# A change to a kernel

A Trainium2 kernel in Tile for eight cores. Each change is traced through the code before it is run; then its result is given, and at the end why.

## The inputs

From the reference program:

~~~python
kernel_name = 'mk_audio_tower_d1_tok_audfeat2048_r4_aa2db9'
~~~

The reference program's inputs, by name, type and shape, before any split over the cores:

~~~text
x: bfloat16 [64, 750, 1]
L0_tok_W: bfloat16 [512, 128]
L0_tok_b: bfloat16 [512]
L0_attn_Wq: bfloat16 [512, 512]
L0_attn_Wk: bfloat16 [512, 512]
L0_attn_Wv: bfloat16 [512, 512]
L0_attn_Wo: bfloat16 [512, 512]
L0_ffn_w_gate_up: bfloat16 [4096, 512]
L0_ffn_w_down: bfloat16 [512, 2048]
~~~

## The kernel

This version passes the check below.

~~~python
import math
import ml_dtypes
import numpy as np
import concourse.bass as bass
from concourse import mybir
from concourse.libnrt import get_dma_mask_from_physical, logical_to_physical_core_id
BF = mybir.dt.bfloat16
F32 = mybir.dt.float32
ACTF = mybir.ActivationFunctionType
ALU = mybir.AluOpType
AX = mybir.AxisListType
ET = mybir.EngineType
NB, NT, D, H, DH = 8, 10, 512, 16, 32
TOK = NB * NT
SR = 104
def input_shard_spec():
    return {
        "x": (("core_a", "core_b", "hbm"), None, None),
        "L0_ffn_w_down": (None, ("core_b", "hbm")),
    }
class Cols:
    def __init__(self):
        self.n, self.parts = 0, []
    def add(self, a):
        full = np.zeros((128, a.shape[1]), np.float32)
        full[: a.shape[0]] = a
        self.parts.append(full)
        s = slice(self.n, self.n + a.shape[1])
        self.n += a.shape[1]
        return s
    def data(self):
        return np.concatenate(self.parts, 1)
def _tables():
    inv = 1.0 / 10000.0 ** (np.arange(0, DH, 2, dtype=np.float64) / DH)
    ang = np.arange(NT, dtype=np.float64)[:, None] * inv[None, :]
    cos = np.concatenate([np.cos(ang), np.cos(ang)], 1).T
    sin = np.concatenate([np.sin(ang), -np.sin(ang)], 1).T
    sc = 1.0 / math.sqrt(DH)
    row_h = np.full(128, -1)
    row_q = np.zeros(128, int)
    for hh in range(2):
        for h in range(4):
            for q in range(NT):
                row_h[hh * 64 + h * NT + q] = hh * 4 + h
                row_q[hh * 64 + h * NT + q] = q
    k = np.arange(NT)
    f, b, s = Cols(), Cols(), Cols()
    C = {}
    C["ropeq"] = f.add(np.tile(np.concatenate([cos, sin], 1) * sc, (4, 1)))
    C["ropek"] = f.add(np.tile(np.concatenate([cos, sin], 1), (4, 1)))
    C["same"] = b.add(((row_h[:SR, None] == row_h[None, :SR]) & (row_h[:SR, None] >= 0)).astype(float))
    C["tieb"] = s.add(np.tile(-4e-6 * k, NB)[None, :])
    sel = np.zeros((NT, SR))
    for p in range(SR):
        if row_h[p] >= 0:
            sel[row_q[p], p] = 1.0
    C["sel"] = s.add(sel)
    caus = np.where(k[None, :] <= np.arange(NT)[:, None], 0.0, -1e30)
    C["caus"] = s.add(np.tile(caus, (1, NB)))
    near = np.abs(np.arange(NT)[:, None] - k[None, :]) <= 1
    C["apart"] = s.add(
        np.concatenate([np.tile(np.where(near == w, caus, -1e30), (1, NB)) for w in (True, False)], 1)
    )
    bm = np.zeros((TOK, TOK))
    for p in range(TOK):
        bm[p, p // NT * NT : p // NT * NT + NT] = 1.0
    C["bmask"] = b.add(bm)
    return C, f.data(), b.data()[:SR], s.data()[:NT]
def kernel(tc, ins, outs):
    with (
        tc.sbuf_pool(name="sb", bufs=1) as sb,
        tc.psum_pool(name="ps", bufs=1) as ps,
        tc.manual_schedule(engines={ET.PE, ET.Activation, ET.DVE, ET.Pool, ET.SP}),
    ):
        _body(tc, ins, outs, sb, ps)
def _body(tc, ins, outs, sb, ps):
    nc = tc.nc
    G = [list(range(8))]
    QN = 4
    NI = 2048 // QN // 128
    NP = QN - 1
    SH = TOK // 2
    C, fnp, bnp, snp = _tables()
    ftab_d = nc.inline_tensor(fnp, name="ftab")
    stab_d = nc.inline_tensor(snp.astype(ml_dtypes.bfloat16), name="stab")
    btab_d = nc.inline_tensor(bnp.astype(ml_dtypes.bfloat16), name="btab")
    pat = sb.tile([TOK, 128], BF, name="pat")
    xa = ins["x"][:, :, :]
    zeros = sb.tile([128, 512], BF, name="zeros")
    nc.vector.memset(zeros[:], 0.0)
    bcol = sb.tile([128, 4], BF, name="bcol")
    nc.scalar.dma_start(out=bcol[:], in_=ins["L0_tok_b"][:].rearrange("(c p) -> p c", p=128))
    nc.gpsimd.dma_start(out=pat[:], in_=bass.AP(xa.tensor, 0, [[750, NB], [64, NT], [1, 128]]))
    identt = sb.tile([128, 128], BF, name="identt")
    nc.gpsimd.memset(identt[:], 0.0)
    nc.gpsimd.affine_select(
        out=identt[:], in_=identt[:], compare_op=ALU.not_equal, fill=1.0, base=0, pattern=[[-1, 128]], channel_multiplier=1
    )
    ident = identt[:]
    ftab = sb.tile([128, fnp.shape[1]], F32, name="ftab_s")
    nc.gpsimd.dma_start(out=ftab[:], in_=ftab_d[:, :])
    def load_T(name, src):
        rows, cols = src.shape
        t = sb.tile([128, cols // 128, rows], BF, name=name)
        nc.sync.dma_start_transpose(out=t[:], in_=src)
        return t
    def load(name, src):
        t = sb.tile([128, src.shape[0] // 128, src.shape[1]], BF, name=name)
        nc.scalar.dma_start(out=t[:], in_=src.rearrange("(r p) i -> p r i", p=128))
        return t
    wtok = load_T("wtok", ins["L0_tok_W"][:, :])
    wq1n = load("wq1n", ins["L0_attn_Wq"][256:512, :])
    wq = [load_T("wq0", ins["L0_attn_Wq"][0:256, :]), sb.tile([128, 4, 256], BF, name="wq1")]
    wk = [load_T(f"wk{a}", ins["L0_attn_Wk"][a * 256 : a * 256 + 256, :]) for a in range(2)]
    won = sb.tile([128, 4, D], BF, name="won")
    for r in range(2):
        nc.sync.dma_start(
            out=won[:, 2 * r : 2 * r + 2],
            in_=ins["L0_attn_Wo"][256 * r : 256 * r + 256, :].rearrange("(r p) i -> p r i", p=128),
        )
    wv = load_T("wv", ins["L0_attn_Wv"][:, :])
    wgu = ins["L0_ffn_w_gate_up"]
    wg = sb.tile([128, 4, NI * 128], BF, name="wg")
    wu = sb.tile([128, 4, NI * 128], BF, name="wu")
    wdn = sb.tile([128, 4, NI * 128], BF, name="wdn")
    wdr = ins["L0_ffn_w_down"][:, :].rearrange("(r p) i -> p r i", p=128)
    def load_wd(hf):
        nc.sync.dma_start(out=wdn[:, 2 * hf : 2 * hf + 2], in_=wdr[:, 2 * hf : 2 * hf + 2])
    for arm in tc.SwitchCoreId([ET.SP], n=256):
        g0 = arm.logical % QN * (NI * 128)
        load_wd(0)
        load_wd(1)
        nc.sync.dma_start_transpose(out=wg[:], in_=wgu[g0 : g0 + NI * 128, :])
        nc.sync.dma_start_transpose(out=wu[:], in_=wgu[2048 + g0 : 2048 + g0 + NI * 128, :])
    ones = sb.tile([128, 128], BF, name="ones")
    nc.vector.memset(ones[:], 1.0)
    eps = sb.tile([128, 1], F32, name="eps")
    nc.vector.memset(eps[:], 1e-5)
    c80 = sb.tile([128, 1], F32, name="c80")
    nc.vector.memset(c80[:], 80.0)
    neg1 = sb.tile([128, NB], F32, name="neg1")
    nc.vector.memset(neg1[:], -1.0)
    tiny = sb.tile([1, 2], F32, name="tiny")
    nc.vector.memset(tiny[:], 0.0)
    nc.scalar.preload_act_table_set("natural_log_exp_and_others")
    negd = sb.tile([128, 1], BF, name="negd")
    nc.vector.memset(negd[:], -1.0 / D)
    qb = [sb.tile([128, 2, NB, 4, NT], BF, name=f"qb{a}") for a in range(2)]
    every = sb.tile([SH, 2, 2, 8, 256], BF, name="every")
    for a in range(2):
        nc.gpsimd.memset(qb[a][:], 0.0)
    stab = sb.tile([NT, snp.shape[1]], BF, name="stab_s")
    nc.gpsimd.dma_start(out=stab[:], in_=stab_d[:, :])
    btab = sb.tile([SR, bnp.shape[1]], BF, name="btab_s")
    bmask = btab[0:TOK, C["bmask"]]
    tieb = stab[0:1, C["tieb"]]
    xp = sb.tile([128, NP, 4, TOK], BF, name="xp")
    rsp = sb.tile([128, NP, TOK], F32, name="rsp")
    yp = sb.tile([NP * SH, 2, 2, 256], BF, name="yp")
    sel3 = sb.tile([NP * SH, SH], BF, name="sel3")
    nc.gpsimd.tensor_tensor(sel3[:], ident[0 : NP * SH, 0:SH], ident[0 : NP * SH, SH : 2 * SH], ALU.add)
    nc.gpsimd.tensor_tensor(sel3[:], sel3[:], ident[0 : NP * SH, 2 * SH : 3 * SH], ALU.add)
    nc.gpsimd.dma_start(out=btab[:], in_=btab_d[:, :])
    def acc4(name):
        return ps.tile([128, 2, 2, TOK], F32, name=name, tag="mm", bufs=4)
    r0 = ps.tile([TOK, D], F32, name="r0", tag="r", bufs=1)
    def warm(n, cols=320):
        for _ in range(n):
            nc.tensor.matmul(r0[:, 0:cols], lhsT=zeros[:, 0:TOK], rhs=zeros[:, 0:cols], start=True, stop=True)
    wqt = [ps.tile([128, 2, 256], BF, name=f"wqt{i}", tag="mm", bufs=4) for i in range(2)]
    qa, ka = [acc4("q0"), acc4("q1")], [acc4("k0"), acc4("k1")]
    warm(9)
    pt_ps = ps.tile([128, TOK], BF, name="pt_ps", tag="sm", bufs=2)
    nc.tensor.transpose(pt_ps[:], pat[:], ident[0:TOK, 0:TOK])
    warm(1)
    ws = [sb.tile([128, 1], F32, name=f"ws{i}") for i in range(2)]
    wjunk = sb.tile([128, 256], BF, name="wjunk")
    nc.scalar.activation(wjunk[:], wtok[:, 0, 0:256], ACTF.Copy, accum_out=ws[0][:])
    nc.vector.tensor_reduce(out=ws[1][:], in_=wtok[:, 0, 256:512], axis=AX.X, op=ALU.add)
    pT = sb.tile([128, TOK], BF, name="pT")
    nc.scalar.copy(pT[:], pt_ps[:])
    wneg = sb.tile([128, 128], BF, name="wneg")
    nc.vector.scalar_tensor_tensor(
        wneg[:], ws[0][:].broadcast_to([128, 128]), ws[1][:], negd[:].broadcast_to([128, 128]), ALU.add, ALU.mult
    )
    bs_ps = ps.tile([128, 4], F32, name="bs_ps", tag="sm", bufs=2)
    nc.tensor.matmul(bs_ps[:], lhsT=ones[:], rhs=bcol[:], start=True, stop=True)
    bs = sb.tile([128, 1], F32, name="bs")
    nc.vector.tensor_reduce(out=bs[:], in_=bs_ps[:], axis=AX.X, op=ALU.add)
    bcc = sb.tile([128, 4], F32, name="bcc")
    nc.vector.scalar_tensor_tensor(bcc[:], bs[:].broadcast_to([128, 4]), -1.0 / D, bcol[:], ALU.mult, ALU.add)
    def token_T(accs, stop):
        for m in range(4):
            nc.tensor.matmul(
                accs[m // 2][:, m % 2, :],
                lhsT=wtok[:, 0, m * 128 : (m + 1) * 128],
                rhs=pT[:],
                start=(m % 2 == 0),
                stop=False,
                skip_group_check=True,
            )
        for acc in accs:
            nc.tensor.matmul(
                acc[:],
                lhsT=wneg[:],
                rhs=pT[:].unsqueeze(1).broadcast_to([128, 2, TOK]),
                start=False,
                stop=stop,
                skip_group_check=True,
            )
    def rstd(sq, name):
        ss = ps.tile([128, TOK], F32, name=name + "_ss", tag="sm", bufs=2)
        for c in range(4):
            nc.tensor.matmul(ss[:], lhsT=ones[:], rhs=sq[:, c, :], start=(c == 0), stop=(c == 3))
        lv = sb.tile([128, TOK], F32, name=name + "_lv")
        nc.scalar.activation(lv[:], ss[:], ACTF.Ln, scale=1.0 / D, bias=eps[:])
        rs = sb.tile([128, TOK], F32, name=name + "_rs")
        nc.scalar.activation(rs[:], lv[:], ACTF.Exp, scale=-0.5)
        return rs, lv
    hT = [ps.tile([128, 2, TOK], F32, name=f"hT{i}", tag=("h", "sm")[i], bufs=(1, 2)[i]) for i in range(2)]
    token_T(hT, True)
    sq1 = sb.tile([128, 4, TOK], BF, name="sq1")
    xT = sb.tile([128, 4, TOK], BF, name="xT")
    vcopy, scopy = nc.vector.tensor_copy, nc.scalar.copy
    for i in range(2):
        s_ = slice(2 * i, 2 * i + 2)
        nc.vector.tensor_tensor(
            xT[:, s_], hT[i][:], bcc[:, s_].unsqueeze(2).broadcast_to([128, 2, TOK]), ALU.add
        )
    nc.scalar.activation(sq1[:, 0:2], xT[:, 0:2], ACTF.Square)
    nc.vector.tensor_tensor(sq1[:, 2:4], xT[:, 2:4], xT[:, 2:4], ALU.mult)
    for i in range(2):
        for c in range(2):
            for r in range(2):
                n = 2 * i + c
                nc.tensor.transpose(
                    wqt[i][:, c, r * 128 : (r + 1) * 128], wq1n[:, r, n * 128 : (n + 1) * 128], ident
                )
    scopy(wq[1][:, 0:2], wqt[0][:])
    rs1, _ = rstd(sq1, "l1")
    perm = sb.tile([128, 128], BF, name="perm")
    for h in range(2):
        nc.gpsimd.tensor_copy(
            perm[:].rearrange("p (h t d) -> p h t d", t=2, d=16)[:, :, h, :],
            ident.rearrange("p (h t d) -> p h t d", t=2, d=16)[:, :, 1 - h, :],
        )
    def proj(acc, w):
        for m in range(2):
            for c in range(4):
                nc.tensor.matmul(
                    acc[:, 0, m, :], lhsT=w[:, c, m * 128 : m * 128 + 128], rhs=xT[:, c, :], start=(c == 0), stop=(c == 3)
                )
    def rope_tab(eng, tab):
        t = sb.tile([128, 2, NB, NT], F32, name=tab + "_t")
        eng.tensor_tensor(
            t[:],
            ftab[:, C[tab]].rearrange("p (i q) -> p i q", i=2).unsqueeze(2).broadcast_to([128, 2, NB, NT]),
            rs1[:].rearrange("p (b q) -> p b q", b=NB).unsqueeze(1).broadcast_to([128, 2, NB, NT]),
            ALU.mult,
        )
        return t[:].rearrange("p i b q -> p i (b q)").unsqueeze(2).broadcast_to([128, 2, 2, TOK])
    def rope_mul(src, tb, name, eng=nc.vector):
        t = sb.tile([128, 2, 2, TOK], BF, name=name)
        eng.tensor_tensor(t[:], src.unsqueeze(1).broadcast_to([128, 2, 2, TOK]), tb, ALU.mult)
        return t
    def rope_add(acc, t, ps_=slice(0, 128)):
        for i, l_ in enumerate((ident, perm[:])):
            nc.tensor.matmul(acc, lhsT=l_[:, ps_], rhs=t[:, i], start=(i == 0), stop=(i == 1))
    def spread(a, src, copy, gs_):
        for g in gs_:
            gs = slice(32 * g, 32 * g + 32)
            copy(
                qb[a][gs].rearrange("p m b h q -> p (m b) h q")[:, :, g, :],
                src[gs].rearrange("p m (b q) -> p (m b) q", q=NT),
            )
    kT = [sb.tile([128, 2, NB, NT], BF, name=f"kT{a}") for a in range(2)]
    def keys(a, copy):
        copy(kT[a][:].rearrange("p m b q -> p m (b q)"), ka[a][:, 1])
    proj(qa[0], wq[0])
    vcopy(wq[1][:, 2:4], wqt[1][:])
    ropeq = rope_tab(nc.vector, "ropeq")
    ropek = rope_tab(nc.vector, "ropek")
    t0 = rope_mul(qa[0][:, 0], ropeq, "qt0")
    proj(qa[1], wq[1])
    q1s = sb.tile([128, 2, TOK], F32, name="q1s")
    scopy(q1s[:], qa[1][:, 0])
    t1 = rope_mul(q1s[:], ropeq, "qt1", nc.gpsimd)
    proj(ka[0], wk[0])
    proj(ka[1], wk[1])
    rope_add(qa[0][:, 1], t0)
    spread(0, qa[0][:, 1], scopy, range(4))
    t = rope_mul(ka[0][:, 0], ropek, "kt0")
    q1b = ps.tile([128, 2, TOK], F32, name="q1b", tag="h", bufs=1)
    rope_add(ka[0][:, 1], t)
    rope_add(qa[1][0:96, 1], t1, slice(0, 96))
    rope_add(q1b[96:128], t1, slice(96, 128))
    t = rope_mul(ka[1][:, 0], ropek, "kt1")
    keys(0, vcopy)
    spread(1, qa[1][:, 1], scopy, (0, 1, 2))
    spread(1, q1b[:], vcopy, (3,))
    rc1 = sb.tile([TOK, 1], F32, name="rc1")
    nc.scalar.dma_start(out=rc1[:], in_=rs1[0:1, :])
    sel = stab[0:NT, C["sel"]]
    caus = stab[0:NT, C["caus"]]
    bd = sb.tile([128, 4, 128], BF, name="bd")
    bneg = sb.tile([1, 1], F32, name="bneg")
    nc.gpsimd.tensor_scalar(bneg[:], bs[0:1, :], -1.0 / D, None, ALU.mult)
    same = sb.tile([SR, SR], F32, name="same")
    nc.gpsimd.tensor_copy(same[:], btab[0:SR, C["same"]])
    nc.gpsimd.tensor_tensor(
        bd[:],
        ident.unsqueeze(1).broadcast_to([128, 4, 128]),
        bcc[:].unsqueeze(2).broadcast_to([128, 4, 128]),
        ALU.mult,
    )
    scs = [ps.tile([SR, NB, NT], F32, name=f"sc{a}", tag="sm", bufs=2) for a in range(2)]
    for a in range(2):
        nc.tensor.matmul(
            scs[a][:].rearrange("p b k -> p (b k)"), lhsT=sel, rhs=caus, start=True, stop=False, skip_group_check=True
        )
    apart = [ps.tile([SR, 2, NB, NT], F32, name=f"xn{a}", tag="mm", bufs=4) for a in range(2)]
    for a in range(2):
        nc.tensor.matmul(
            apart[a][:].rearrange("p t b k -> p (t b k)"),
            lhsT=sel,
            rhs=stab[0:NT, C["apart"]],
            start=True,
            stop=False,
            skip_group_check=True,
        )
    nident = sb.tile([128, 128], BF, name="nident")
    nc.gpsimd.tensor_scalar(nident[:], ident, -1.0, None, ALU.mult)
    rope_add(ka[1][:, 1], t)
    keys(1, vcopy)
    def scores(a):
        for m in range(2):
            for b in range(NB):
                nc.tensor.matmul(
                    scs[a][m * 64 : m * 64 + 40, b, :],
                    lhsT=qb[a][:, m, b].rearrange("p h q -> p (h q)"),
                    rhs=kT[a][:, m, b, :],
                    start=False,
                    stop=(m == 1 and b == NB - 1),
                    skip_group_check=True,
                )
    def scores_apart(a):
        for m in range(2):
            for b in range(NB):
                nc.tensor.matmul(
                    apart[a][m * 64 : m * 64 + 40, :, b, :],
                    lhsT=qb[a][:, m, b].rearrange("p h q -> p (h q)"),
                    rhs=kT[a][:, m, b, :].unsqueeze(1).broadcast_to([128, 2, NT]),
                    start=False,
                    stop=(m == 1 and b == NB - 1),
                    skip_group_check=True,
                )
    scores(0)
    scores_apart(0)
    woc = sb.tile([128, 4, D], BF, name="woc")
    wt = []
    wmp = ps.tile([128, 4], F32, name="wmp", tag="h", bufs=1)
    def wo_turn(c, rs_=range(4)):
        if rs_[0] == 0:
            wt.append(ps.tile([128, D], BF, name=f"wt{c}", tag="mm", bufs=4))
        for r in rs_:
            nc.tensor.transpose(wt[c][:, r * 128 : (r + 1) * 128], won[:, r, c * 128 : (c + 1) * 128], ident)
    scores(1)
    scores_apart(1)
    wo_turn(0)
    wo_turn(1)
    for c in range(4):
        for r in range(4):
            nc.tensor.matmul(
                wmp[:, c : c + 1], lhsT=won[:, r, c * 128 : (c + 1) * 128], rhs=negd[:], start=(r == 0), stop=(r == 3)
            )
    def bc8(t):
        return t[:].unsqueeze(2).broadcast_to([SR, NB, NT])
    def two(shape, name, dt=F32):
        return [sb.tile(shape, dt, name=f"{name}{a}") for a in range(2)]
    SM, FU = [SR, NB], [SR, NB, NT]
    def top_of(src, name):
        t = sb.tile(SM, F32, name=name)
        nc.vector.tensor_reduce(out=t[:], in_=src, axis=AX.X, op=ALU.max)
        return t
    def total_of(src, name):
        t = sb.tile(SM, F32, name=name)
        nc.vector.tensor_reduce(out=t[:], in_=src, axis=AX.X, op=ALU.add)
        return t
    def inverse_of(src, name):
        t = sb.tile(SM, F32, name=name)
        nc.vector.reciprocal(t[:], src[:])
        return t
    e1, m1, m2, x2d = two(FU, "e1"), [None, None], [None, None], [None, None]
    eb, ez = two(FU, "eb"), two(FU, "ez")
    def less_top(a):
        s = sb.tile(FU, F32, name=f"as{a}")
        nc.vector.tensor_tensor(s[:], scs[a][:], bc8(m1[a]), ALU.subtract)
        nc.scalar.activation(e1[a][:], s[:], ACTF.Exp)
    def apart_less_top(a):
        x2d[a] = sb.tile([SR, 2, NB, NT], F32, name=f"xs{a}")
        nc.vector.tensor_tensor(
            x2d[a][:],
            apart[a][:],
            m2[a][:].unsqueeze(1).unsqueeze(3).broadcast_to([SR, 2, NB, NT]),
            ALU.subtract,
        )
        nc.scalar.activation(eb[a][:], x2d[a][:, 0], ACTF.Exp)
        c = sb.tile(FU, F32, name=f"cl{a}")
        nc.scalar.activation(c[:], x2d[a][:, 1], ACTF.Relu, scale=-1.0, bias=c80[0:SR, :])
        nc.scalar.activation(ez[a][:], c[:], ACTF.Exp, scale=-1.0, bias=c80[0:SR, :])
    m1[0] = top_of(scs[0][:], "m10")
    less_top(0)
    m1[1] = top_of(scs[1][:], "m11")
    m2[0] = top_of(apart[0][:, 0], "m20")
    less_top(1)
    apart_less_top(0)
    d1, r1 = [None, None], [None, None]
    d1[0] = total_of(e1[0][:], "d10")
    m2[1] = top_of(apart[1][:, 0], "m21")
    d1[1] = total_of(e1[1][:], "d11")
    r1[0] = inverse_of(d1[0], "r10")
    nc.gpsimd.remote_dma_hostgen_rebase()
    v = sb.tile([TOK, D], BF, name="v")
    v_ps = ps.tile([TOK, D], F32, name="v_ps", tag="r", bufs=1)
    def values(cs):
        for c in cs:
            nc.tensor.matmul(v_ps[:], lhsT=xT[:, c, :], rhs=wv[:, c, :], start=(c == 0), stop=(c == 3))
    def col_sum(a, p):
        tsf = tss[a][:].rearrange("p b k -> p (b k)")
        nc.tensor.matmul(tsf, lhsT=same[:], rhs=p[:].rearrange("p b k -> p (b k)"), start=False, stop=True)
        values(((), (1, 2, 3))[a])
    tss = [ps.tile(FU, F32, name=f"ts{a}", tag="sm", bufs=2) for a in range(2)]
    for a in range(2):
        nc.tensor.matmul(
            tss[a][:].rearrange("p b k -> p (b k)"), lhsT=ones[0:1, 0:SR], rhs=tieb, start=True, stop=False
        )
    values((0,))
    p1 = two(FU, "p1")
    def scale(a):
        nc.vector.tensor_tensor(p1[a][:], e1[a][:], bc8(r1[a]), ALU.mult)
        col_sum(a, p1[a])
    r1[1] = inverse_of(d1[1], "r11")
    scale(0)
    scale(1)
    apart_less_top(1)
    wh, ebn = two(FU, "wh"), two(FU, "ebn")
    bmr = sb.tile([TOK, TOK], BF, name="bmr")
    def join(a, eng):
        d2 = total_of(eb[a][:], f"d2{a}")
        w = sb.tile(FU, F32, name=f"w{a}")
        eng.tensor_tensor(w[:], ez[a][:], bc8(d2), ALU.add)
        nc.gpsimd.tensor_tensor(w[:], w[:], neg1[0:SR, :].unsqueeze(2).broadcast_to(FU), ALU.pow)
        nc.gpsimd.tensor_tensor(wh[a][:], ez[a][:], w[:], ALU.mult)
        r2 = inverse_of(d2, f"r2{a}")
        return lambda: nc.gpsimd.tensor_tensor(ebn[a][:], eb[a][:], bc8(r2), ALU.mult)
    norm0 = join(0, nc.vector)
    wo_turn(2)
    wo_turn(3)
    wmn = sb.tile([128, 4], F32, name="wmn")
    nc.scalar.copy(wmn[:], wmp[:])
    woneg = sb.tile([128, 4], BF, name="woneg")
    nc.scalar.copy(woneg[:], wmp[:])
    def wo_out(c):
        nc.scalar.activation(woc[:, c, :], wt[c][:], ACTF.Identity, bias=wmn[:, c : c + 1])
    for c in range(3):
        wo_out(c)
    nc.gpsimd.tensor_copy(rsp[0:1, 0, 0:1], p1[0][0:1, 0, 0:1])
    at = [ps.tile([128, 2, TOK], F32, name="at0", tag="mm", bufs=4)]
    h2 = [ps.tile([128, 2, TOK], F32, name=f"h2{i}", tag=("h", "mm")[i], bufs=(1, 4)[i]) for i in range(2)]
    token_T(h2, False)
    for m in range(4):
        nc.tensor.matmul(
            h2[m // 2][:, m % 2, :], lhsT=bd[:, m, :], rhs=ones[:, 0:TOK], start=False, stop=False, skip_group_check=True
        )
    wd = sb.tile([128, NI, D], BF, name="wd")
    wdt = [None, None]
    wdt[0] = ps.tile([128, 2, D], BF, name="wdt0", tag="mm", bufs=4)
    at.append(ps.tile([128, 1, TOK], F32, name="at1", tag="mm", bufs=4))
    wdt[1] = ps.tile([128, 2, D], BF, name="wdt1", tag="r", bufs=1)
    def wd_out(i, t):
        (nc.scalar.copy if i else nc.vector.tensor_copy)(wd[:, 2 * i + t], wdt[i][:, t])
    def wd_turn(i, rs_=range(4)):
        for r in rs_:
            for t in range(2):
                c = 2 * i + t
                nc.tensor.transpose(
                    wdt[i][:, t, r * 128 : (r + 1) * 128], wdn[:, r, c * 128 : (c + 1) * 128], ident
                )
    wd_turn(0, (0, 1))
    hot, hw, hwb = two(FU, "hot"), two(FU, "hw"), two(FU, "hwb", BF)
    def is_top(a):
        mx = top_of(tss[a][:], f"hm{a}")
        nc.vector.tensor_tensor(hot[a][:], tss[a][:], bc8(mx), ALU.is_ge)
    is_top(0)
    norm1 = join(1, nc.vector)
    norm0()
    norm1()
    is_top(1)
    nc.scalar.copy(v[:], v_ps[:])
    aT = sb.tile([128, 4, TOK], BF, name="aT")
    bm = bmr[:].unsqueeze(1).broadcast_to([TOK, 4, TOK]).rearrange("p h (b q) -> p h b q", b=NB)
    tp = [ps.tile([TOK, SR], F32, name=f"tp{a}", tag="sm", bufs=2) for a in range(2)]
    tps = [sb.tile([TOK, SR], BF, name=f"tps{a}") for a in range(2)]
    def turn(a, p):
        for i, (l_, r_) in enumerate(((hwb[a], ident), (p, nident[:]))):
            nc.tensor.matmul(
                tp[a][:], lhsT=l_[:].rearrange("p b k -> p (b k)"), rhs=r_[0:SR, 0:SR], start=(i == 0), stop=(i == 1)
            )
        if a == 0:
            wd_turn(0, (2, 3))
    bh = [None, None]
    for a in range(2):
        nc.vector.tensor_tensor(hw[a][:], hot[a][:], wh[a][:], ALU.mult)
        nc.scalar.copy(hwb[a][:], hw[a][:])
    for a in range(2):
        bh[a] = top_of(hw[a][:], f"bh{a}")
    nc.vector.tensor_scalar(bmr[:], bmask, rc1[:], None, ALU.mult)
    for a in range(2):
        p = sb.tile(FU, BF, name=f"p2{a}")
        nc.vector.scalar_tensor_tensor(p[:], bc8(bh[a]), -1.0, ebn[a][:], ALU.add, ALU.mult)
        turn(a, p)
    wd_turn(1, (0, 1, 3))
    nc.vector.tensor_copy(tps[0][:], tp[0][:])
    nc.scalar.copy(tps[1][:], tp[1][:])
    wo_out(3)
    at.append(ps.tile([128, 1, TOK], F32, name="at2", tag="sm", bufs=2))
    for m in range(4):
        a, mm, ai = m // 2, m % 2, max(m - 1, 0)
        pb = sb.tile([TOK, 4, NB, NT], BF, name=f"pb{m}")
        src = tps[a][:, mm * 64 : mm * 64 + 40].rearrange("p (h q) -> p h q", h=4)
        nc.vector.tensor_tensor(pb[:], src.unsqueeze(2).broadcast_to([TOK, 4, NB, NT]), bm, ALU.mult)
        for g in range(4):
            h = m * 4 + g
            nc.tensor.matmul(
                at[ai][32 * g : 32 * g + 32, mm if m < 2 else 0, :],
                lhsT=v[:, 32 * h : 32 * h + 32],
                rhs=pb[:, g].rearrange("p b q -> p (b q)"),
                start=True,
                stop=True,
            )
        if m == 1:
            wd_turn(1, (2,))
        if m:
            nc.scalar.copy((aT[:, 0:2], aT[:, 2:3], aT[:, 3:4])[ai], at[ai][:])
    for t in range(2):
        wd_out(0, t)
    for c in range(4):
        for m in range(4):
            nc.tensor.matmul(
                h2[m // 2][:, m % 2, :],
                lhsT=woc[:, c, m * 128 : (m + 1) * 128],
                rhs=aT[:, c, :],
                start=False,
                stop=(m % 2 == 1 and c == 3),
                skip_group_check=True,
            )
    mn = ps.tile([1, TOK], F32, name="mn", tag="sm", bufs=2)
    nc.tensor.matmul(mn[:], lhsT=wneg[:, 0:1], rhs=pT[:], start=True, stop=False)
    for c in range(4):
        nc.tensor.matmul(mn[:], lhsT=woneg[:, c : c + 1], rhs=aT[:, c, :], start=False, stop=(c == 3))
    x2 = sb.tile([128, 4, TOK], BF, name="x2")
    sq2 = sb.tile([128, 4, TOK], BF, name="sq2")
    nc.scalar.copy(x2[:, 0:2], h2[0][:])
    nc.vector.tensor_copy(x2[:, 2:4], h2[1][:])
    nc.scalar.activation(sq2[:, 0:2], h2[0][:], ACTF.Square)
    nc.vector.tensor_tensor(sq2[:, 2:4], x2[:, 2:4], x2[:, 2:4], ALU.mult)
    wd_out(1, 0)
    mrow = sb.tile([1, TOK], F32, name="mrow")
    nc.vector.tensor_scalar(mrow[:], mn[:], bneg[:], -1.0, ALU.add, ALU.mult)
    mean = sb.tile([SH, 2], F32, name="mean")
    for s in range(2):
        nc.sync.dma_start(out=mean[:, s : s + 1], in_=mrow[0:1, s * SH : s * SH + SH])
    def gate_up(w, acc, x, t0, n):
        for t in range(n):
            for c in range(4):
                nc.tensor.matmul(
                    acc[:, t],
                    lhsT=w[:, c, (t0 + t) * 128 : (t0 + t + 1) * 128],
                    rhs=x(c),
                    start=(c == 0),
                    stop=(c == 3),
                )
    def act_in(gp, rs, n, cols, name):
        gs = sb.tile([128, n, cols], F32, name=name + "_gs")
        nc.vector.tensor_tensor(gs[:], gp[:], rs.unsqueeze(1).broadcast_to([128, n, cols]), ALU.mult)
        sg = sb.tile([128, n, cols], F32, name=name + "_sg")
        nc.scalar.activation(sg[:], gs[:], ACTF.Silu)
        return sg
    def act_out(sg, up, n, cols, name):
        hh = sb.tile([128, n, cols], BF, name=name + "_hh")
        nc.vector.tensor_tensor(hh[:], sg[:], up[:], ALU.mult)
        return hh
    with tc.collective(replica_groups=G, shared_outs=[xp[:], rsp[:], yp[:], every[:]], sems=13) as cc:
        s_r, s_l, *s_p = cc.sems
        s_x, s_y, s_g = s_p[:NP], s_p[NP : NP + 4], s_p[NP + 4 :]
        def arms():
            for arm in tc.SwitchCoreId([ET.Pool], n=256):
                src = int(arm) % 128
                def to(lg, arm=arm, src=src):
                    dst = logical_to_physical_core_id(lg, arm.node_id_4)
                    return dst, get_dma_mask_from_physical(src, dst), get_dma_mask_from_physical(dst, src)
                yield arm, arm.logical, to
        sent = {}
        def send(arm, to, out, in_, sem):
            dst, mask, _ = to
            cc.remote_dma(
                out, in_, remote_sem=sem, pid=dst % 8, routing_id=arm.pa.rid, dma_engine_mask=mask, local_sem=s_l
            )
            sent[int(arm)] = sent.get(int(arm), 0) + ones_in(mask)
        def ones_in(m):
            return bin(m).count("1")
        QE = 16
        for arm, lg, to in arms():
            for j in range(NP):
                assert ones_in(to(lg ^ (j + 1))[2]) == QE
                send(arm, to(lg ^ (j + 1)), xp[:, j], x2[:], s_x[j])
        gp = ps.tile([128, NI, TOK], F32, name="gp", tag="mm", bufs=4)
        up = ps.tile([128, NI, TOK], F32, name="up", tag="h", bufs=1)
        gate_up(wg, gp, lambda c: x2[:, c, :], 0, 2)
        rs2, lv2 = rstd(sq2, "l2")
        std2 = sb.tile([128, TOK], F32, name="std2")
        nc.scalar.activation(std2[:], lv2[:], ACTF.Exp, scale=0.5)
        rc2 = sb.tile([SH, 2], F32, name="rc2")
        for s in range(2):
            nc.sync.dma_start(out=rc2[:, s : s + 1], in_=rs2[0:1, s * SH : s * SH + SH])
        nc.scalar.preload_act_table_set("silu_and_others")
        gate_up(wg, gp[:, 2:4], lambda c: x2[:, c, :], 2, 2)
        gate_up(wu, up, lambda c: x2[:, c, :], 0, NI)
        for arm, lg, to in arms():
            for j in range(NP):
                send(arm, to(lg ^ (j + 1)), rsp[:, j], rs2[:], s_r)
        x2s = sb.tile([128, 4, TOK], F32, name="x2s")
        nc.gpsimd.tensor_tensor(x2s[:], x2[:], std2[:].unsqueeze(1).broadcast_to([128, 4, TOK]), ALU.mult)
        cc.wait_inc(s_r, NP * QE, acquire=[rsp[:]])
        sg = act_in(gp, rs2[:], NI, TOK, "own")
        wd_out(1, 1)
        PC = NP * TOK
        gq = [ps.tile([128, 2, PC], F32, name=f"gq{i}", tag="mm", bufs=4) for i in range(NI // 2)]
        for j in range(NP):
            cc.wait_inc(s_x[j], QE, acquire=[xp[:, j]])
            for i, js in (((0, (0,)), (1, (0,))), (), ((0, (1, 2)), (1, (1, 2))))[j]:
                for jj in js:
                    gate_up(wg, gq[i][:, :, jj * TOK : (jj + 1) * TOK], lambda c: xp[:, jj, c, :], 2 * i, 2)
        gs = [sb.tile([128, NI, NP, SH], F32, name=f"gs{s}") for s in range(2)]
        sgq = [sb.tile([128, NI, NP, SH], F32, name=f"sgq{s}") for s in range(2)]
        hq = [[sb.tile([128, 2, NP * SH], BF, name=f"hq{s}{i}") for i in range(2)] for s in range(2)]
        uq = [ps.tile([128, NI, NP * SH], F32, name=f"uq{s}", tag="mm", bufs=4) for s in range(2)]
        def gate_in(i, s):
            ts = slice(s * SH, s * SH + SH)
            nc.vector.tensor_tensor(
                gs[s][:, 2 * i : 2 * i + 2],
                gq[i][:].rearrange("p t (j s q) -> p t j s q", j=NP, s=2)[:, :, :, s],
                rsp[:, :, ts].unsqueeze(1).broadcast_to([128, 2, NP, SH]),
                ALU.mult,
            )
        for s in range(2):
            ts = slice(s * SH, s * SH + SH)
            for i in range(NI // 2):
                gate_in(i, s)
            nc.scalar.activation(sgq[s][:], gs[s][:], ACTF.Silu)
            gate_up(wu, uq[s], lambda c: xp[:, :, c, ts], 0, NI)
        for s in range(2):
            for i in range(NI // 2):
                ts = slice(2 * i, 2 * i + 2)
                nc.vector.tensor_tensor(
                    hq[s][i][:], sgq[s][:, ts].rearrange("p t j q -> p t (j q)"), uq[s][:, ts], ALU.mult
                )
            if s == 0:
                hh = act_out(sg, up, NI, TOK, "own")
        of = outs[0][:, :, :].rearrange("b n d -> (b n) d").rearrange("(r p) d -> p r d", r=8)
        pieces = [(s, f) for f in range(2) for s in range(2)]
        z = sb.tile([128, 4, TOK], BF, name="z")
        def own_start(f):
            return ps.tile([128, 2, TOK], F32, name=f"po{f}", tag="mm", bufs=4)
        def own(f, po, c):
            cs = slice((2 * f + c) * 128, (2 * f + c + 1) * 128)
            for t in range(NI):
                nc.tensor.matmul(
                    po[:, c, :], lhsT=wd[:, t, cs], rhs=hh[:, t, :], start=(t == 0), stop=(t == NI - 1)
                )
        def residual(f, po):
            fs = slice(2 * f, 2 * f + 2)
            nc.vector.tensor_tensor(z[:, fs], po[:], x2s[:, fs], ALU.add)
        ys = sb.tile([NP * SH, 2, 2, 256], BF, name="ys")
        pp = [ps.tile([NP * SH, 256], F32, name=f"pp{i}", tag="mm", bufs=4) for i in range(4)]
        def down(i, t):
            s, f = pieces[i]
            nc.tensor.matmul(
                pp[i][:],
                lhsT=hq[s][t // 2][:, t % 2],
                rhs=wd[:, t, f * 256 : f * 256 + 256],
                start=(t == 0),
                stop=(t == NI - 1),
            )
        def ready(i, copy):
            s, f = pieces[i]
            copy(ys[:, s, f], pp[i][:])
        po0 = own_start(0)
        for i, copy in enumerate((scopy, scopy, scopy, scopy)):
            for t in range(NI):
                down(i, t)
            ready(i, copy)
            if i == 0:
                for c in range(2):
                    own(0, po0, c)
                residual(0, po0)
        for arm, lg, to in arms():
            for i, (s, f) in enumerate(pieces):
                for j in range(NP):
                    js = slice(j * SH, j * SH + SH)
                    send(arm, to(lg ^ (j + 1)), yp[js, s, f], ys[js, s, f], s_y[i])
        po1 = own_start(1)
        sm = [
            [
                ps.tile([SH, 128], F32, name=f"sm{i}{k}", tag=tag, bufs={"r": 1, "h": 1, "sm": 2, "mm": 4}[tag])
                for k, tag in enumerate((("r", "h"), ("sm", "mm"), ("sm", "mm"))[i])
            ]
            for i in range(3)
        ]
        def own_rows(i):
            s, f = pieces[i]
            for c in range(2):
                nc.tensor.matmul(
                    sm[i][c][:], lhsT=z[:, 2 * f + c, s * SH : s * SH + SH], rhs=ident,
                    start=True, stop=False, skip_group_check=True,
                )
        def finish(i):
            s, f = pieces[i]
            cc.wait_inc(s_y[i], NP * QE, acquire=[yp[:, s, f]])
            rc, mean_ = rc2[:, s : s + 1], mean[:, s : s + 1]
            for k, t in enumerate(sm[i]):
                nc.tensor.matmul(
                    t[:], lhsT=sel3[:], rhs=yp[:, s, f, k * 128 : k * 128 + 128], start=False, stop=True, skip_group_check=True
                )
            for k, t in enumerate(sm[i]):
                o_ = every[:, s, f, 0, k * 128 : k * 128 + 128]
                if k:
                    nc.scalar.activation(o_, t[:], ACTF.Identity, scale=rc, bias=mean_)
                else:
                    nc.vector.tensor_scalar(o_, t[:], rc, mean_, ALU.mult, ALU.add)
        own_rows(0)
        finish(0)
        for c in range(2):
            own(1, po1, c)
        residual(1, po1)
        sm.append([ps.tile([SH, 128], F32, name=f"sm3{k}", tag="rh"[k], bufs=1) for k in range(2)])
        for i in range(1, 4):
            own_rows(i)
            finish(i)
        for arm, lg, to in arms():
            r = lg % 8
            for i, (s, f) in enumerate(pieces):
                if r:
                    send(arm, to(lg - r), every[:, s, f, r, :], every[:, s, f, 0, :], s_g[i])
                else:
                    cc.wait_inc(
                        s_g[i], sum(ones_in(to(lg + q)[2]) for q in range(1, 8)), acquire=[every[:, s, f]]
                    )
            cc.wait_inc(s_l, sent[int(arm)], block_collective=True)
        for arm in tc.SwitchCoreId([ET.SP], n=256):
            if arm.logical % 8 == 0:
                for s, f in pieces:
                    nc.sync.dma_start(
                        out=of[s * SH : s * SH + SH, :, f * 256 : f * 256 + 256], in_=every[:, s, f]
                    )
~~~

## The check

Each version is built for the chip and then run in the instruction-level simulator with its race detector on. The run must end, and the outputs must be finite and agree with the reference within bounds. A version can fail by a data race, a semaphore race, a deadlock, NaN or inf, wrong values, a read of memory that it has not written, or a refusal by the build. The simulator fills memory that was never written with NaN and refuses most reads of bytes that still belong to an earlier tile. Tile gives a tile its slot at its first write; tiles of one tag take their slots in the order in which the code first writes them, while other ready work may be reordered; a deadlock over slots is found when the kernel is built.

## Change 1, to the kernel above

~~~diff
--- before.py
+++ after.py
@@ -136,8 +136,8 @@
     nc.vector.memset(ones[:], 1.0)
     eps = sb.tile([128, 1], F32, name="eps")
     nc.vector.memset(eps[:], 1e-5)
-    c80 = sb.tile([128, 1], F32, name="c80")
-    nc.vector.memset(c80[:], 80.0)
+    c40 = sb.tile([128, 1], F32, name="c40")
+    nc.vector.memset(c40[:], 40.0)
     neg1 = sb.tile([128, NB], F32, name="neg1")
     nc.vector.memset(neg1[:], -1.0)
     tiny = sb.tile([1, 2], F32, name="tiny")
@@ -406,8 +406,8 @@
         )
         nc.scalar.activation(eb[a][:], x2d[a][:, 0], ACTF.Exp)
         c = sb.tile(FU, F32, name=f"cl{a}")
-        nc.scalar.activation(c[:], x2d[a][:, 1], ACTF.Relu, scale=-1.0, bias=c80[0:SR, :])
-        nc.scalar.activation(ez[a][:], c[:], ACTF.Exp, scale=-1.0, bias=c80[0:SR, :])
+        nc.scalar.activation(c[:], x2d[a][:, 1], ACTF.Relu, bias=c40[0:SR, :])
+        nc.scalar.activation(ez[a][:], c[:], ACTF.Exp, scale=-1.0, bias=c40[0:SR, :])
     m1[0] = top_of(scs[0][:], "m10")
     less_top(0)
     m1[1] = top_of(scs[1][:], "m11")
@@ -445,25 +445,18 @@
     apart_less_top(1)
     wh, ebn = two(FU, "wh"), two(FU, "ebn")
     bmr = sb.tile([TOK, TOK], BF, name="bmr")
-    def join(a, eng):
-        d2 = total_of(eb[a][:], f"d2{a}")
+    d2 = [None, None]
+    def join(a):
+        d2[a] = total_of(eb[a][:], f"d2{a}")
         w = sb.tile(FU, F32, name=f"w{a}")
-        eng.tensor_tensor(w[:], ez[a][:], bc8(d2), ALU.add)
-        nc.gpsimd.tensor_tensor(w[:], w[:], neg1[0:SR, :].unsqueeze(2).broadcast_to(FU), ALU.pow)
-        nc.gpsimd.tensor_tensor(wh[a][:], ez[a][:], w[:], ALU.mult)
-        r2 = inverse_of(d2, f"r2{a}")
-        return lambda: nc.gpsimd.tensor_tensor(ebn[a][:], eb[a][:], bc8(r2), ALU.mult)
-    norm0 = join(0, nc.vector)
-    wo_turn(2)
-    wo_turn(3)
-    wmn = sb.tile([128, 4], F32, name="wmn")
-    nc.scalar.copy(wmn[:], wmp[:])
-    woneg = sb.tile([128, 4], BF, name="woneg")
-    nc.scalar.copy(woneg[:], wmp[:])
-    def wo_out(c):
-        nc.scalar.activation(woc[:, c, :], wt[c][:], ACTF.Identity, bias=wmn[:, c : c + 1])
-    for c in range(3):
-        wo_out(c)
+        nc.vector.tensor_tensor(w[:], ez[a][:], bc8(d2[a]), ALU.mult)
+        lw = sb.tile(FU, F32, name=f"lw{a}")
+        nc.scalar.activation(lw[:], w[:], ACTF.Ln, bias=1.0)
+        nc.scalar.activation(wh[a][:], lw[:], ACTF.Exp, scale=-1.0)
+    def norm(a):
+        r2 = inverse_of(d2[a], f"r2{a}")
+        nc.gpsimd.tensor_tensor(ebn[a][:], eb[a][:], bc8(r2), ALU.mult)
+    join(0)
     nc.gpsimd.tensor_copy(rsp[0:1, 0, 0:1], p1[0][0:1, 0, 0:1])
     at = [ps.tile([128, 2, TOK], F32, name="at0", tag="mm", bufs=4)]
     h2 = [ps.tile([128, 2, TOK], F32, name=f"h2{i}", tag=("h", "mm")[i], bufs=(1, 4)[i]) for i in range(2)]
@@ -492,10 +485,10 @@
         mx = top_of(tss[a][:], f"hm{a}")
         nc.vector.tensor_tensor(hot[a][:], tss[a][:], bc8(mx), ALU.is_ge)
     is_top(0)
-    norm1 = join(1, nc.vector)
-    norm0()
-    norm1()
+    join(1)
+    norm(0)
     is_top(1)
+    norm(1)
     nc.scalar.copy(v[:], v_ps[:])
     aT = sb.tile([128, 4, TOK], BF, name="aT")
     bm = bmr[:].unsqueeze(1).broadcast_to([TOK, 4, TOK]).rearrange("p h (b q) -> p h b q", b=NB)
@@ -512,9 +505,19 @@
     for a in range(2):
         nc.vector.tensor_tensor(hw[a][:], hot[a][:], wh[a][:], ALU.mult)
         nc.scalar.copy(hwb[a][:], hw[a][:])
+    wmn = sb.tile([128, 4], F32, name="wmn")
+    nc.scalar.copy(wmn[:], wmp[:])
+    woneg = sb.tile([128, 4], BF, name="woneg")
+    nc.scalar.copy(woneg[:], wmp[:])
+    def wo_out(c):
+        nc.scalar.activation(woc[:, c, :], wt[c][:], ACTF.Identity, bias=wmn[:, c : c + 1])
+    for c in range(2):
+        wo_out(c)
     for a in range(2):
         bh[a] = top_of(hw[a][:], f"bh{a}")
     nc.vector.tensor_scalar(bmr[:], bmask, rc1[:], None, ALU.mult)
+    wo_turn(2)
+    wo_turn(3)
     for a in range(2):
         p = sb.tile(FU, BF, name=f"p2{a}")
         nc.vector.scalar_tensor_tensor(p[:], bc8(bh[a]), -1.0, ebn[a][:], ALU.add, ALU.mult)
~~~

### Trace

1. The diff in order.
 - `c80` (80.0) becomes `c40` (40.0), a `[128, 1]` F32 tile filled by a DVE memset.
 - In `apart_less_top`, the Relu loses `scale=-1.0`; both biases become `c40[0:SR, :]`.
 - `join` loses its `eng` argument and the Pool add, pow and multiply. It now makes `w`, `lw` and `wh` with a DVE multiply, then Ln and Exp on ACT. `d2` becomes a list, and the returned lambda becomes `norm(a)`.
 - `wo_turn(2)`, `wo_turn(3)`, the copies of `wmp` and the `wo_out` loop leave their place after `norm0`. Tags "mm" and "h" are touched.
 - `join(1)`, `norm(0)`, `is_top(1)`, `norm(1)` stand in a new order.
 - After the `hwb` copies come `wmn`, `woneg`, the definition of `wo_out` and `for c in range(2)`. After `bmr` come `wo_turn(2)` and `wo_turn(3)`.

2. Does the new arithmetic give the same weight? Let x be `x2d[a][:, 1]`. Before, c = relu(80 - x), so ez = exp(80 - c) = exp(min(x, 80)) and wh = ez / (ez + d2). Now c = relu(x + 40), so ez = exp(40 - c) = exp(min(40, -x)). Then w = ez * d2, lw = ln(1 + w) and wh = exp(-lw) = 1 / (1 + d2 * e^-x) = e^x / (e^x + d2). For x = 0 and d2 = 2 both forms give 1/3. For the masked x near -1e30, c = 0 and ez = e^40, about 2.4e17. `eb` holds at most ten values of at most 1, so d2 is at most 10 and w is at most about 2.4e18, finite in F32; wh is then about 4e-19 or a little more. The former value was 0. The formulas agree and no inf arises.

3. Are the operands legal and written? `c40` is memset under that name before its reads, and no printed line still reads `c80`. `lw` and `w` are fully written before use. `d2[a]` is set by `join(a)` before `norm(a)`: `join(0)`, `join(1)`, `norm(0)`, `is_top(1)`, `norm(1)`. The immediate `bias=1.0` on Ln is a form the Trainium skill's ScalarE page describes, scale and bias being immediates or pointers. Ln and Exp share `natural_log_exp_and_others`, which is preloaded. `neg1` now has no reader, which is harmless.

4. Does the later read of `wmp` close a cycle over tag "h"? `h2[0]` has tag "h" with one buffer, held by `wmp`. Its first write in `token_T(h2, False)` must follow both copies of `wmp` on ACT, which now stand later in the code. ACT before them runs the Ln and Exp of both joins, `nc.scalar.copy(v[:], v_ps[:])` and two `hwb` copies. The copy of `v` needs `values`, issued on PE ahead of `token_T`. `hwb` needs `hw`, thus `hot`, thus `tss`, also filled by PE ahead of `token_T`. DVE before `hw` has only joins, tops and reciprocals; Pool has `norm`. None needs `h2`. PE waits for ACT, but ACT does not wait for that part of PE, so there is no cycle.

5. Tag "mm", four slots, by hand. `apart[0]`, `apart[1]`, `wt[0]`, `wt[1]` hold them after the scores. Next in first-write order come `h2[1]` and `wdt[0]`, into the slots of `apart[0]` and `apart[1]`, freed by `apart_less_top(0)` and `(1)`. Then `wt[2]` follows `wo_out(0)` and `wt[3]` follows `wo_out(1)`; both calls are on ACT and need only `wmn` and the earlier transposes. `at[0]` comes next in the loop over m. `h2[1]` and `wdt[0]` are still alive, so a slot must come from `wt[2]` or `wt[3]`. `wo_out(3)` reads `wt[3]` before the loop. Who reads `wt[2]`?

6. Counting the calls of `wo_out`. The old code ran `for c in range(3)` and, unchanged after the `tps` copies, `wo_out(3)`: c = 0, 1, 2, 3. The new loop is `for c in range(2):`, giving c = 0, 1. The printed remainder after the last hunk runs `turn(a, p)`, `wd_turn(1, (0, 1, 3))`, the two `tps` copies and `wo_out(3)`. No added line calls `wo_out(2)`. The set is 0, 1, 3, so `wt[2]` has only its four transposes as accessors, which frees its slot for `at[0]`. `at[1]` can use the slot of `wt[3]`. The slots do not lock up.

7. What does the missing call leave? The sole writer of `woc` is `nc.scalar.activation(woc[:, c, :], wt[c][:], ...)`. `woc[:, 2, :]`, 512 BF elements on each of 128 partitions, is written by nothing. The tile has its own name in a pool with `bufs=1`, so no earlier tile filled it on behalf of this one.

8. Is that slice read? The output projection runs `for c in range(4): for m in range(4)` with `lhsT=woc[:, c, m * 128 : (m + 1) * 128]`. The first trips c = 0 read written columns. At c = 2, m = 0 the matmul takes `woc[:, 2, 0:128]`, and the three trips after it take the rest. c = 3 is written. So four matmuls load never-written weights, on every core and every schedule. The memory holds the simulator's NaN fill; the products accumulate into `h2[0]` and `h2[1]`, pass to `x2`, `sq2`, the remote copies and the outputs.

9. The remaining places. `bm` reads `bmr` after its `tensor_scalar` as before. `tp` follows `is_top` on tag "sm". `woneg` is written before the `mn` matmuls. `bh` and `p` keep their writers. The added `norm` calls on Pool read `eb` and `r2`, both written.

10. Weighing. The arithmetic and slot order hold. The certain fault is the c = 2 slice of `woc`, read by the projection without any writer; the NaN in `h2` and the outputs is its consequence and comes after the read. The forecast is a failure by a read of memory never written, with NaN as the form it might be reported in instead.

Verdict before the run: it reads memory that it has not written, or goes out of bounds (chance of passing: 2 in 100).

### Result

The version read memory that it had not written, or went out of bounds.

~~~text
concourse.bass_interp.WorkerFailure: Worker process crashed during simulation: 1 (exit code 1), 2 (exit code 1), 3 (exit code 1), 4 (exit code 1), 5 (exit code 1), 6 (exit code 1), 7 (exit code 1), 8 (exit code 1)
Worker 1 raised RuntimeError: Attempt to read data for sbuf tensor woc_1376 (id: 63) accessed memory that's uninitialized
(The other workers' errors are in this exception's `raised`, and on stderr.)
~~~

## Trying a fix

Steps 6 to 8 found this fault: `woc_1376` in the message is `woc`, whose c = 2 slice lacks its `wo_out` call. The repair must supply `wo_out(2)` after `wo_turn(2)`; `range(3)` in the earlier loop would index `wt[2]` before it exists. Beside `wo_out(3)` fits.

~~~diff
--- before.py
+++ after.py
@@ -526,4 +526,5 @@
     nc.vector.tensor_copy(tps[0][:], tp[0][:])
     nc.scalar.copy(tps[1][:], tp[1][:])
+    wo_out(2)
     wo_out(3)
     at.append(ps.tile([128, 1, TOK], F32, name="at2", tag="sm", bufs=2))
~~~

All four slices of `woc` are then written before the projection. The new reader holds the slot of `wt[2]` until ACT has copied `tps[1]`; that copy needs only `turn(1, p)`, which PE issues before its first write of `at[0]`, so no cycle over tag "mm" arises. The hidden risk is the value error of the Ln and Exp form, never yet compared with the reference; by the arithmetic it is small. Chance of passing: 92 in 100.

The patched version passed the check.

The run confirms that the one added call cures the fault and that the slot order and the new values pass; it tests no other placement, and the patched version was not run on a chip. The patch keeps all of change 1 and adds only the evacuation that the data needs. The line after `wo_out(3)` would serve as well by the code, since it too precedes the projection.

## Why change 1 failed

The deciding rule is the check's ban on reading memory that nothing has written. Before the change, `for c in range(3)` together with the later `wo_out(3)` met it, giving one evacuation for each slice that the projection reads.

A chip would be harmed too, by the code: `aT[:, 2, :]` would be multiplied by whatever those bytes held, so the share of heads 8 to 11 in every column of the projection's output would be wrong (not run).

The trace in hindsight. Step 6 decided it: it listed the calls as 0, 1, 3 against the four slices the projection reads; steps 7 and 8 closed it.

One statement in step 8, repeated in step 10 as "the NaN in `h2` and the outputs", is false as an account of the run: the products "pass to `x2`, `sq2`, the remote copies and the outputs". The read of `woc` itself was refused, so no NaN travelled that far.

Step 1's "Pool add" is false: both calls passed `nc.vector` as `eng`, so the removed add ran on DVE; only the pow and the multiplies were on Pool.

Step 2's "about 4e-19 or a little more" is only a lower bound taken from d2 = 10. In a row with masked entries the near window leaves at most two unmasked keys, q - 1 and q, so d2 lies between 1 and 2 and the masked `wh` is about 2e-18 to 4e-18, which is still negligible.

The failing run crashed during simulation, so the build had accepted the slot order of steps 4 and 5. It left the numerical agreement of step 2 open; the patched version's outputs agree with the reference within the check's bounds.

To carry over. When a change moves a loop of evacuation calls and splits it around other work, list the indices called before and after, and match them against every slice the consumer's loop reads.
